# A change to a kernel

A Trainium2 kernel in Tile for eight cores. Each change is traced through the code before it is run; then its result is given, and at the end why.

## The inputs

From the reference program:

~~~python
kernel_name = 'mk_prb_d2_jaxref_r4_139f95'
~~~

The reference program's inputs, by name, type and shape, before any split over the cores:

~~~text
L0_attn_x: bfloat16 [4, 1024, 256]
L0_attn_W_qkv: bfloat16 [256, 768]
L0_attn_b_qkv: bfloat16 [768]
L0_attn_W_out: bfloat16 [256, 256]
L0_attn_b_out: bfloat16 [256]
L0_ffn_Wq: bfloat16 [256, 256]
L0_ffn_routers: bfloat16 [255, 256]
L0_ffn_leaf_keys: bfloat16 [256, 256]
L0_ffn_leaf_values: bfloat16 [256, 256]
L0_ffn_Wout_w: bfloat16 [256, 256]
L0_ffn_Wout_b: bfloat16 [256]
L1_attn_W_kqv: bfloat16 [256, 768]
L1_attn_b_kqv: bfloat16 [768]
L1_attn_W_o: bfloat16 [256, 256]
L1_attn_b_o: bfloat16 [256]
L1_ffn_router_w: bfloat16 [256, 8]
L1_ffn_gate_w: bfloat16 [8, 256, 256]
L1_ffn_up_w: bfloat16 [8, 256, 256]
L1_ffn_down_w: bfloat16 [8, 256, 256]
L1_ffn_shared_gate_w: bfloat16 [256, 512]
L1_ffn_shared_up_w: bfloat16 [256, 512]
L1_ffn_shared_down_w: bfloat16 [512, 256]
~~~

## The kernel

This version passes the check below.

~~~python
import ml_dtypes
import numpy as np
from concourse import mybir, bass
from concourse.libnrt import PhysicalAddress, get_dma_mask_from_physical, logical_to_physical_core_id
F32 = mybir.dt.float32
BF = mybir.dt.bfloat16
ACT = mybir.ActivationFunctionType
ALU = mybir.AluOpType
AX = mybir.AxisListType
POOL = mybir.EngineType.Pool
def input_shard_spec():
    return {"L0_attn_x": (("core_a", "core_b"), None, None)}
def _bf(a):
    return np.ascontiguousarray(a).astype(ml_dtypes.bfloat16)
def _phys(arm, rank):
    lg = arm.logical - arm.logical % 8 + rank
    return logical_to_physical_core_id(lg, arm.node_id_4, trn_type="TRN2")
def kernel(tc, ins, outs):
    nc = tc.nc
    out = outs[0]
    I = {k: v for k, v in ins.items()}
    par = nc.sync.partition_id() & 1
    kap = np.arange(128)
    mask_np = np.zeros((2, 128, 2, 128), np.float32)
    for p in range(2):
        for q in range(2):
            mask_np[p, :, q] = ((2 * kap + q)[:, None] <= (2 * kap + p)[None, :])
    sel_np = np.zeros((128, 4), np.float32)
    for r in range(4):
        sel_np[32 * r + 16, r] = 1.0
    pm_np = np.zeros((128, 2), np.float32)
    for m in range(2):
        pm_np[:, m] = ((kap // 16) % 2 == m)
    big = 2.0 ** 60
    ap_np = np.zeros((128, 16, 32), np.float32)
    bp_np = np.zeros((128, 16, 32), np.float32)
    ng_np = np.zeros((128, 4), np.float32)
    for t in range(128):
        ap_np[t, :, 16 + t % 8] = 1.0
        bp_np[t, :, 16:24] = -big
        bp_np[t, :, 16 + t % 8] = 0.0
    for r in range(4):
        for a in range(4):
            ng_np[32 * r + a, a] = -1.0
    s4_np = np.zeros((128, 32), np.float32)
    for p_ in range(128):
        s4_np[p_, 4 * (p_ // 16) + (p_ % 16) // 4] = 1.0
    m4_np = (kap[:, None] % 4 == np.arange(4)[None, :]).astype(np.float32)
    cons_np = np.concatenate([np.eye(128), s4_np, m4_np, ng_np, sel_np, pm_np, ap_np[:, 0, 16:32], bp_np[:, 0, 16:32]], 1)
    d_con = nc.inline_tensor(_bf(cons_np), "c_con")
    d_mask = nc.inline_tensor(_bf(mask_np), "c_mask")
    d_cT = nc.dram_tensor("cT_scratch", [2, 8, 256], BF, kind="Internal")
    from contextlib import ExitStack
    with ExitStack() as es:
        P = es.enter_context
        cp = P(tc.sbuf_pool(name="const", bufs=1))
        wk = P(tc.sbuf_pool(name="work", bufs=2))
        def ct(shape, dt, name):
            return cp.tile(shape, dt, name=name)
        con = ct([128, 206], BF, "con")
        nc.scalar.dma_start(out=con[:], in_=d_con[:, :])
        xt = ct([128, 4, 256], BF, "xt")
        gat = [ct([128, 4, 2, 2, 256], BF, f"gat{h}") for h in range(2)]
        for h in range(2):
            for b in range(4):
                (nc.vector if 4 * h + b >= 5 else nc.gpsimd).memset(gat[h][:, b], 0.0)
        xv = I["L0_attn_x"][:, :, :].rearrange("o (j i q) d -> q i (o j) d", q=2, i=128)
        for h in range(2):
            nc.sync.dma_start(out=xt[:, 2 * h:2 * h + 2], in_=xv[bass.ds(par, 1), :, 2 * h:2 * h + 2].rearrange("o i j d -> (o i) j d"))
        ident = con[:, 0:128]
        sel4 = con[:, 128:160]
        m4 = con[:, 160:164]
        negd = con[:, 164:168]
        sel = con[:, 168:172]
        pmb = con[:, 172:174]
        def load_w(name, cols, kb, eng):
            t = ct([128, kb, cols], BF, "w_" + name)
            eng.dma_start(out=t[:], in_=I[name][:, :].rearrange("(k p) c -> p k c", p=128))
            return t
        rout = ct([128, 2, 256], BF, "rout")
        nc.vector.memset(rout[:, 1, :], 0.0)
        nc.scalar.dma_start(out=rout[:, 0, :], in_=I["L0_ffn_routers"][0:128, :])
        nc.scalar.dma_start(out=rout[0:127, 1, :], in_=I["L0_ffn_routers"][128:255, :])
        Wq = load_w("L0_ffn_Wq", 256, 2, nc.scalar)
        Wqkv = load_w("L0_attn_W_qkv", 768, 2, nc.sync)
        bqkv = ct([1, 768], BF, "bqkv")
        nc.scalar.dma_start(out=bqkv[:], in_=I["L0_attn_b_qkv"][:].rearrange("(o n) -> o n", o=1))
        lval = load_w("L0_ffn_leaf_values", 256, 2, nc.sync)
        Wow = load_w("L0_ffn_Wout_w", 256, 2, nc.sync)
        WoutP = ct([128, 4, 256], BF, "WoutP")
        for c in range(2):
            nc.sync.dma_start(out=WoutP[64 * c:64 * c + 64], in_=I["L0_attn_W_out"][:, :].rearrange("(q p) c -> p q c", p=64))
        bo0 = ct([128, 256], BF, "bo0")
        nc.sync.dma_start(out=bo0[:], in_=I["L0_attn_b_out"][:].rearrange("(o n) -> o n", o=1).broadcast_to([128, 256]))
        bo1 = ct([128, 256], BF, "bo1")
        nc.sync.dma_start(out=bo1[:], in_=I["L0_ffn_Wout_b"][:].rearrange("(o n) -> o n", o=1).broadcast_to([128, 256]))
        Wkqv = load_w("L1_attn_W_kqv", 768, 2, nc.sync)
        bkqv = ct([128, 6], BF, "bkqv")
        nc.sync.dma_start(out=bkqv[:], in_=I["L1_attn_b_kqv"][:].rearrange("(m p) -> p m", p=128))
        bk, bv = bkqv[:, 0:2], bkqv[:, 4:6]
        mask = ct([128, 2, 128], BF, "mask")
        nc.sync.dma_start(out=mask[:], in_=d_mask[bass.ds(par, 1), :, :, :].rearrange("o p q c -> (o p) q c"))
        rw = load_w("L1_ffn_router_w", 8, 2, nc.sync)
        sgw = load_w("L1_ffn_shared_gate_w", 512, 2, nc.sync)
        suw = load_w("L1_ffn_shared_up_w", 512, 2, nc.sync)
        sdw = load_w("L1_ffn_shared_down_w", 256, 4, nc.sync)
        gw, uw, dw = [], [], []
        for e in range(8):
            for lst, nm in ((gw, "L1_ffn_gate_w"), (uw, "L1_ffn_up_w"), (dw, "L1_ffn_down_w")):
                t = ct([128, 2, 256], BF, f"{nm}_{e}")
                nc.sync.dma_start(out=t[:], in_=I[nm][e, :, :].rearrange("(k p) c -> p k c", p=128))
                lst.append(t)
        Wo = ct([128, 4, 256], BF, "Wo")
        wo_v = I["L1_attn_W_o"][:, :].rearrange("(m r v d) c -> r d m v c", m=2, r=4, v=2)
        bo = ct([1, 256], BF, "bo")
        nc.sync.dma_start(out=bo[:], in_=I["L1_attn_b_o"][:].rearrange("(o n) -> o n", o=1))
        WoN = load_w("L1_attn_W_o", 256, 2, nc.sync)
        halfneg = ct([128, 4], F32, "halfneg")
        nc.vector.memset(halfneg[:], -0.5)
        ones = ct([1, 128], BF, "ones")
        nc.vector.memset(ones[:], 1.0)
        zrow = ct([1, 512], BF, "zrow")
        nc.vector.memset(zrow[:], 0.0)
        An, Bn, Vn, mxp = [], [], [], []
        for i in range(2):
            for lst, nm, c0 in ((An, "An", 174), (Bn, "Bn", 190)):
                t = ct([128, 16, 32], BF, f"{nm}{i}")
                nc.vector.tensor_copy(t[:, :, 16:32], con[:, c0:c0 + 16].unsqueeze(1).broadcast_to([128, 16, 16]))
                lst.append(t)
            t = ct([128, 16, 32], BF, f"Vn{i}")
            nc.vector.memset(t[:], 0.0)
            nc.vector.memset(t[:, :, 16:17], 1.0)
            Vn.append(t)
            t = ct([128, 4, 32], BF, f"mx{i}")
            nc.vector.memset(t[:], 0.0)
            mxp.append(t)
        pm = ct([128, 2], F32, "pm")
        nc.vector.tensor_copy(pm[:], pmb)
        nc.vector.memset(Wo[:], 0.0)
        for r in range(4):
            for m in range(2):
                nc.sync.dma_start(out=Wo[32 * r:32 * r + 16, 2 * m:2 * m + 2, :], in_=wo_v[r, :, m])
        x1 = ct([128, 4, 256], F32, "x1")
        xnT = ct([128, 4, 2, 128], BF, "xnT")
        x1T = [ct([128, 2, 256], BF, f"x1T{h}") for h in range(2)]
        xall = [ct([128, 2, 2, 256], BF, f"xall{h}") for h in range(2)]
        KT = [ct([128, 2, 4, 128], BF, f"KT{h}") for h in range(2)]
        QE = [ct([128, 2, 2, 256], BF, f"QE{h}") for h in range(2)]
        V = [ct([128, 4, 16, 32], BF, f"V{h}") for h in range(2)]
        res = [ct([128, 2, 256], BF, f"res{h}") for h in range(2)]
        On = [ct([128, 4, 256], BF, f"Onh{h}") for h in range(2)]
        lall = ct([128, 2, 4, 8], F32, "lall")
        cc = P(tc.collective(replica_groups=[list(range(8))], sems=4,
                             shared_outs=[t[:] for t in xall] + [t[:] for t in gat]))
        def layernorm(src, dst, tiles, nm):
            n = len(tiles)
            st = wk.tile([128, n, 6], F32, name="st" + nm, tag="st")
            mv = wk.tile([128, n, 2], F32, name="mv" + nm, tag="mv")
            rs = wk.tile([128, n], F32, name="rs" + nm, tag="rs")
            ve = wk.tile([128, n], F32, name="ve" + nm, tag="ve")
            for a, j in enumerate(tiles):
                nc.vector.bn_stats(st[:, a, :], src[:, j, :])
                nc.vector.bn_aggr(mv[:, a, :], st[:, a, :])
            nc.vector.tensor_scalar(ve[:], mv[:, :, 1], 1e-5, None, ALU.add)
            nc.gpsimd.tensor_tensor(rs[:], ve[:], halfneg[:, 0:n], ALU.pow)
            for a, j in enumerate(tiles):
                nc.vector.tensor_scalar(dst[:, a, :], src[:, j, :], mv[:, a, 0:1], rs[:, a:a + 1],
                                        ALU.subtract, ALU.mult)
        psum = P(tc.psum_pool(name="psum", bufs=1))
        def s_unit():
            return psum.tile([128, 2, 512], F32, name="S", tag="S", bufs=2)
        def pt(shape, dt, name, tag):
            return psum.tile(shape, dt, name=name, tag=tag)
        alt = [0]
        def galt():
            alt[0] += 1
            return "GA" if alt[0] % 2 else "GB"
        def transposed(src, nm, tag):
            t = pt([128, 2, 256], BF, "tp" + nm, tag)
            for a in range(2):
                for b in range(2):
                    nc.tensor.transpose(t[:, b, a * 128:(a + 1) * 128], src[:, a, b * 128:(b + 1) * 128], ident)
            s = ct([128, 2, 256], BF, "T" + nm)
            nc.scalar.copy(s[:], t[:])
            return s
        def fold(lt, rhs, nm, tag):
            o = ct([128, 2, 256], BF, nm)
            gp = pt([128, 2, 256], F32, "f" + nm, tag)
            for a in range(2):
                for k in range(2):
                    nc.tensor.matmul(gp[:, a, :], lt[:, k, a * 128:(a + 1) * 128], rhs[:, k, :], start=(k == 0), stop=(k == 1))
            nc.scalar.copy(o[:], gp[:])
            return o
        wv = Wqkv[:].rearrange("p k (h c) -> p k h c", c=48)
        bv3 = bqkv[:].rearrange("o (h c) -> o h c", c=48)
        def l0_ln(H):
            xn = wk.tile([128, 2, 256], BF, name="xn", tag="xn")
            layernorm(xt, xn, [2 * H, 2 * H + 1], "a")
            return xn
        def l0_xt(H, a, xn, gt):
            j = 2 * H + a
            tp = pt([128, 2, 128], BF, "xtp", gt())
            for k in range(2):
                nc.tensor.transpose(tp[:, k, :], xn[:, a, k * 128:(k + 1) * 128], ident)
            nc.scalar.copy(xnT[:, j], tp[:])
        def l0_gate(H, a, gt, g):
            j = 2 * H + a
            zp = pt([128, 256], F32, "zp", gt())
            for k in range(2):
                nc.tensor.matmul(zp[:], xnT[:, j, k, :], FV["G"][:, k, :], start=(k == 0), stop=(k == 1))
            nc.scalar.activation(g[:, a], zp[:], ACT.Tanh, scale=0.5)
        def l0_qkv(H, a, gt):
            j = 2 * H + a
            XT = []
            for n3, dst in enumerate((An[a], Bn[a], Vn[a])):
                qp = pt([128, 16, 16], F32, "qp", gt())
                c0 = 16 * n3
                for k in range(2):
                    nc.tensor.matmul(qp[:], xnT[:, j, k, :], wv[:, k, :, c0:c0 + 16], start=(k == 0), stop=False)
                nc.tensor.matmul(qp[:], ones[:], bv3[:, :, c0:c0 + 16], start=False, stop=True)
                nc.scalar.copy(dst[:, :, 0:16], qp[:])
                T = wk.tile([128, 32, 16], BF, name=f"XT{n3}", tag=f"XT{n3}")
                nc.vector.transpose(T[:].rearrange("p t h -> p h t"), dst[:])
                XT.append(T[:].rearrange("p t h -> p (t h)"))
            return XT
        def l0_max(H, a, XT, gt):
            AT, BT, VT = XT
            mx = mxp[a]
            Vg = wk.tile([128, 4, 4, 32], BF, name="Vg", tag="Vg")
            for rp in range(2):
                S1 = s_unit()
                for tb in range(4):
                    for c in range(2):
                        cs = slice(128 * tb + 64 * c, 128 * tb + 64 * c + 64)
                        for q in range(2):
                            r = 2 * rp + q
                            nc.tensor.matmul(S1[64 * c:64 * c + 64, q, 64 * tb:64 * tb + 64], AT[32 * r:32 * r + 32, cs],
                                             BT[32 * r:32 * r + 32, cs], start=True, stop=True, tile_position=(32 * r, 64 * c))
                for tb in range(4):
                    for q in range(2):
                        r = 2 * rp + q
                        nc.tensor.matmul(S1[:, q, 256 + 32 * tb:288 + 32 * tb], VT[32 * r:32 * r + 32, 128 * tb:128 * tb + 128],
                                         ident[32 * r:32 * r + 32, 32 * r:32 * r + 32], start=True, stop=True, tile_position=(32 * r, 0))
                with nc.allow_low_precision("bf16 row max"):
                    nc.vector.tensor_reduce(mx[:, 2 * rp:2 * rp + 2, 0:4], S1[:, :, 0:256].rearrange("p r (b c) -> p r b c", c=64), AX.X, ALU.max)
                nc.scalar.copy(Vg[:, 2 * rp:2 * rp + 2], S1[:, :, 256:384].rearrange("p r (b c) -> p r b c", c=32))
            mtp = pt([128, 128], BF, "mtp", gt())
            nc.tensor.transpose(mtp[:], mx[:].rearrange("p r c -> p (r c)"), ident)
            mxT = wk.tile([128, 128], BF, name="mxT", tag="mxT")
            nc.vector.tensor_copy(mxT[:], mtp[:])
            return Vg, mxT
        def l0_exp(H, a, XT, mxT):
            AT, BT, VT = XT
            Pm = wk.tile([128, 4, 4, 128], BF, name="Pm", tag="Pm")
            for rp in range(2):
                S2 = s_unit()[:].rearrange("p r (b c) -> p r b c", c=128)
                for tb in range(4):
                    cs = slice(128 * tb, 128 * tb + 128)
                    for q in range(2):
                        r = 2 * rp + q
                        nc.tensor.matmul(S2[:, q, tb, :], BT[32 * r:32 * r + 32, cs], AT[32 * r:32 * r + 32, cs],
                                         start=True, stop=False, tile_position=(32 * r, 0))
                    for q in range(2):
                        r = 2 * rp + q
                        nc.tensor.matmul(S2[:, q, tb, :], negd[32 * r:32 * r + 32, tb:tb + 1].broadcast_to([32, 128]),
                                         mxT[32 * r:32 * r + 32, :], start=False, stop=True, tile_position=(32 * r, 0))
                nc.scalar.activation(Pm[:, 2 * rp:2 * rp + 2], S2, ACT.Exp, scale=0.25)
            return Pm
        def l0_tree(H, th):
            f = wk.tile([128, 2, 256, 2], F32, name="f", tag="f", bufs=1)
            nc.vector.tensor_scalar(f[:, :, :, 1], th[:], 0.5, 0.5, ALU.mult, ALU.add)
            nc.vector.tensor_scalar(f[:, :, :, 0], th[:], -0.5, 0.5, ALU.mult, ALU.add)
            def outer(nm, n, k, lo, hi, dt=F32):
                o = wk.tile([128, 2, n * k], dt, name=nm, tag=nm)
                nc.vector.tensor_tensor(o[:].rearrange("p a (n k) -> p a n k", k=k), lo.unsqueeze(3).broadcast_to([128, 2, n, k]), hi, ALU.mult)
                return o
            def lev(l):
                return f[:, :, (1 << l) - 1:(2 << l) - 1, :]
            def flat(l):
                return lev(l).rearrange("p a n b -> p a (n b)")
            P67 = outer("P67", 128, 2, flat(6), lev(7))
            P45 = outer("P45", 32, 2, flat(4), lev(5))
            P23 = outer("P23", 8, 2, flat(2), lev(3))
            P01 = outer("P01", 2, 2, flat(0), lev(1))
            P47 = outer("P47", 64, 4, P45[:], P67[:].rearrange("p a (n k) -> p a n k", k=4))
            P03 = outer("P03", 4, 4, P01[:], P23[:].rearrange("p a (n k) -> p a n k", k=4))
            return outer("lpb", 16, 16, P03[:], P47[:].rearrange("p a (n k) -> p a n k", k=16), BF)
        def l0_lpt(H, lpb, gt):
            lpT = wk.tile([128, 2, 2, 128], BF, name="lpT", tag="lpT")
            ltp = pt([128, 2, 2, 128], BF, "ltp", gt())
            for a in range(2):
                for k in range(2):
                    nc.tensor.transpose(ltp[:, a, k, :], lpb[:, a, k * 128:(k + 1) * 128], ident)
            nc.scalar.copy(lpT[:], ltp[:])
            return lpT
        def l0_back(H, a, Pm, Vg, lpT):
            j = 2 * H + a
            O0 = pt([128, 4, 4, 32], F32, "O0", "O")
            for r in range(4):
                for tb in range(4):
                    nc.tensor.matmul(O0[:, r, tb, 0:17], Pm[:, r, tb, :], Vg[:, r, tb, 0:17], start=True, stop=True)
            R0 = wk.tile([128, 16], F32, name="R0", tag="R0")
            nc.vector.reciprocal(R0[:].rearrange("p (r b) -> p r b", r=4), O0[:, :, :, 16])
            R4 = wk.tile([128, 16, 4], F32, name="R4", tag="R4")
            nc.vector.tensor_tensor(R4[:], R0[:].unsqueeze(2).broadcast_to([128, 16, 4]), m4.unsqueeze(1).broadcast_to([128, 16, 4]), ALU.mult)
            On4 = wk.tile([128, 16, 4, 16], BF, name="On4", tag="On4")
            for c in range(2):
                gs = slice(8 * c, 8 * c + 8)
                nc.vector.tensor_tensor(On4[:, gs], O0[:].rearrange("p r b d -> p (r b) d")[:, gs, 0:16].unsqueeze(2).broadcast_to([128, 8, 4, 16]),
                                        R4[:, gs].unsqueeze(3).broadcast_to([128, 8, 4, 16]), ALU.mult)
            CT = pt([128, 8, 32], F32, "CT", "O")
            for g8 in range(8):
                for c in range(2):
                    nc.tensor.matmul(CT[64 * c:64 * c + 64, g8, :], On4[:, 8 * c + g8].rearrange("p h d -> p (h d)"), sel4, start=True, stop=True,
                                     tile_position=(0, 64 * c))
            cT = wk.tile([128, 64, 4], BF, name="cT", tag="cT")
            nc.scalar.copy(cT[:].rearrange("p t h -> p (t h)"), CT[:].rearrange("p b c -> p (b c)"))
            apt = s_unit()
            aps = [apt[:, 0, 0:256], apt[:, 1, 0:256]]
            for k in range(2):
                for c in range(2):
                    nc.tensor.matmul(aps[c][64 * c:64 * c + 64, :], lpT[:, a, k, 64 * c:64 * c + 64], FV["Vp"][:, k, :], start=(k == 0), stop=False,
                                     tile_position=(0, 64 * c))
            for hq in range(4):
                for c in range(2):
                    nc.tensor.matmul(aps[c][64 * c:64 * c + 64, :], cT[64 * c:64 * c + 64, :, hq], WoutP[64 * c:64 * c + 64, hq, :],
                                     start=False, stop=(hq == 3), tile_position=(64 * c, 64 * c))
            for c in range(2):
                nc.vector.tensor_tensor(x1[64 * c:64 * c + 64, j, :], aps[c][64 * c:64 * c + 64, :], xb[64 * c:64 * c + 64, j, :], ALU.add)
        def l0_end(H, gt):
            xm = wk.tile([128, 2, 256], BF, name="xm", tag="xm")
            layernorm(x1, xm, [2 * H, 2 * H + 1], "b")
            for a in range(2):
                tp = pt([128, 2, 128], BF, "xtp2", gt())
                for k in range(2):
                    nc.tensor.transpose(tp[:, k, :], xm[:, a, k * 128:(k + 1) * 128], ident)
                nc.scalar.copy(x1T[H][:, :, a * 128:(a + 1) * 128], tp[:])
            for arm in tc.SwitchCoreId([POOL], n=512):
                r = arm.logical % 8
                me = int(arm) % 128
                nsem = 0
                for peer in (r, r ^ 1):
                    ph = _phys(arm, peer)
                    pa = PhysicalAddress.from_phys(ph)
                    mk = get_dma_mask_from_physical(me, ph)
                    cc.remote_dma(xall[H][:, r % 2], x1T[H][:], remote_sem=cc.sems[H], pid=pa.pnc,
                                  routing_id=pa.rid, dma_engine_mask=mk)
                    nsem += bin(get_dma_mask_from_physical(ph, me)).count("1")
                cc.wait_inc(cc.sems[H], nsem, acquire=[xall[H][:]])
        FV = {}
        def prep_gate():
            rT = transposed(rout, "rT", "GA")
            FV["G"] = fold(Wq, rT, "G", "O")
        def prep_leaf():
            lT = transposed(lval, "lT", "GA")
            wT = transposed(Wow, "wT", "O")
            FV["Vp"] = fold(lT, wT, "Vp", "GA")
        def layer0(H, xn, gt, first):
            l0_xt(H, 0, xn, gt)
            XT0 = l0_qkv(H, 0, gt)
            if first:
                prep_gate()
            l0_xt(H, 1, xn, gt)
            th = wk.tile([128, 2, 256], F32, name="th0", tag="th0")
            for a in range(2):
                l0_gate(H, a, gt, th)
            V0, m0 = l0_max(H, 0, XT0, gt)
            lpb = l0_tree(H, th)
            XT1 = l0_qkv(H, 1, gt)
            P0 = l0_exp(H, 0, XT0, m0)
            if first:
                prep_leaf()
            V1, m1 = l0_max(H, 1, XT1, gt)
            lpT = l0_lpt(H, lpb, gt)
            P1 = l0_exp(H, 1, XT1, m1)
            l0_back(H, 0, P0, V0, lpT)
            l0_back(H, 1, P1, V1, lpT)
            l0_end(H, gt)
        def l1_kv(H, gt):
            for i in range(4):
                l1_kv_piece(H, i, gt)
        def l1_kv_piece(H, i, gt):
            if i < 2:
                m = i
                kp = pt([128, 512], F32, "kp", gt())
                for k in range(2):
                    nc.tensor.matmul(kp[:], Wkqv[:, k, m * 128:(m + 1) * 128], xall[H][:, :, k, :], start=(k == 0), stop=(k == 1))
                nc.scalar.activation(KT[H][:, m].rearrange("p (c q) i -> p q c i", q=2), kp[:].rearrange("p (q c i) -> p q c i", q=2, c=2), ACT.Identity, bias=bk[:, m:m + 1])
            else:
                vp = pt([128, 2, 256], F32, "vp", gt())
                for c in range(2):
                    kb = 2 * (i - 2) + c
                    for k in range(2):
                        nc.tensor.matmul(vp[:, c], xall[H][:, c, k, 128 * (i - 2):128 * (i - 2) + 128], Wkqv[:, k, 512:768], start=(k == 0), stop=(k == 1))
                nc.scalar.copy(V[H][:, 2 * (i - 2):2 * (i - 2) + 2, :, 0:16], vp[:].rearrange("p c (h d) -> p c h d", d=16))
        bqf = ct([128, 2], F32, "bqf")
        def l1_q(H, gt):
            for m in range(2):
                qp = pt([128, 256], F32, "qp1", gt())
                for k in range(2):
                    nc.tensor.matmul(qp[:], Wkqv[:, k, 256 + m * 128:256 + (m + 1) * 128], x1T[H][:, k, :], start=(k == 0), stop=(k == 1))
                for v in range(2):
                    nc.vector.tensor_scalar(QE[H][:, m, v], qp[:], bqf[:, m:m + 1], pm[:, v:v + 1], ALU.add, ALU.mult)
        cbcs = [None, None]
        def l1_router(H, gt):
            l1_router_b(H, l1_router_a(H, gt), gt)
        def l1_router_a(H, gt):
            comb = wk.tile([128, 2, 8], BF, name="comb", tag="comb")
            for a in range(2):
                lp = pt([128, 8], F32, "lp", gt())
                for k in range(2):
                    nc.tensor.matmul(lp[:], x1T[H][:, k, a * 128:(a + 1) * 128], rw[:, k, :], start=(k == 0), stop=(k == 1))
                lg = wk.tile([128, 8], F32, name="lg", tag="lg")
                nc.vector.tensor_copy(lg[:], lp[:])
                t8 = wk.tile([128, 8], F32, name="t8", tag="t8")
                nc.vector.max(t8[:], lg[:])
                ng = wk.tile([128, 1], F32, name="ng", tag="ng")
                nc.vector.tensor_scalar(ng[:], t8[:, 0:1], -1.0, None, ALU.mult)
                ex = wk.tile([128, 8], F32, name="ex", tag="ex")
                sm = wk.tile([128, 1], F32, name="sm1", tag="sm1")
                nc.scalar.activation(ex[:], lg[:], ACT.Exp, bias=ng[:], accum_out=sm[:])
                nc.vector.reciprocal(sm[:], sm[:])
                nc.vector.scalar_tensor_tensor(ex[:], lg[:], t8[:, 1:2], ex[:], ALU.is_ge, ALU.mult)
                nc.vector.tensor_scalar(comb[:, a, :], ex[:], sm[:], None, ALU.mult)
            return comb
        def l1_router_b(H, comb, gt):
            ctp = pt([8, 256], BF, "ctp1", gt())
            for a in range(2):
                nc.tensor.transpose(ctp[:, a * 128:(a + 1) * 128], comb[:, a, :], ident)
            cTs = wk.tile([8, 256], BF, name="cTs", tag="cTs")
            nc.vector.tensor_copy(cTs[:], ctp[:])
            nc.sync.dma_start(out=d_cT[H], in_=cTs[:])
            cbc = wk.tile([128, 8, 256], BF, name="cbc", tag="cbc")
            nc.sync.dma_start(out=cbc[:], in_=d_cT[H].unsqueeze(0).broadcast_to([128, 8, 256]))
            cbcs[H] = cbc
        Ys = [None, None]
        blocks = [[(sgw, suw, None, sdw, f, f) for f in range(4)] +
                  [(gw[e], uw[e], e, dw[e], f, f) for e in range(8) for f in range(2)] for _ in range(2)]
        xs_c = {}
        def start_y(H):
            Ys[H] = pt([128, 2, 256], F32, "Y", "Y")
            nc.tensor.matmul(Ys[H][:], zrow[:, 0:128], zrow[:], start=True, stop=False)
        pend = []
        def moe_up(H, gt):
            gwt, uwt, e, dwt, fb, kd = blocks[H].pop(0)
            xu = x1T[H]
            if e is not None:
                if (H, e) not in xs_c:
                    xs = wk.tile([128, 2, 256], BF, name="xs", tag="xs", bufs=4)
                    nc.gpsimd.tensor_tensor(xs[:], x1T[H][:], cbcs[H][:, e, :].unsqueeze(1).broadcast_to([128, 2, 256]), ALU.mult)
                    xs_c[H, e] = xs
                xu = xs_c[H, e]
            gu = pt([128, 2, 256], F32, "gu", gt())
            for k in range(2):
                nc.tensor.matmul(gu[:, 0, :], gwt[:, k, fb * 128:(fb + 1) * 128], x1T[H][:, k, :], start=(k == 0), stop=(k == 1))
            for k in range(2):
                nc.tensor.matmul(gu[:, 1, :], uwt[:, k, fb * 128:(fb + 1) * 128], xu[:, k, :], start=(k == 0), stop=(k == 1))
            th = wk.tile([128, 256], BF, name="th", tag="th", bufs=4)
            nc.scalar.activation(th[:], gu[:, 0, :], ACT.Tanh, scale=0.5)
            sg = wk.tile([128, 256], BF, name="sg", tag="sg", bufs=4)
            nc.vector.scalar_tensor_tensor(sg[:], th[:], 1.0, gu[:, 0, :], ALU.add, ALU.mult)
            hh = wk.tile([128, 256], BF, name="hh", tag="hh", bufs=4)
            nc.vector.scalar_tensor_tensor(hh[:], gu[:, 1, :], 0.5, sg[:], ALU.mult, ALU.mult)
            pend.append((H, hh, dwt, kd))
        def moe_down():
            H, hh, dwt, kd = pend.pop(0)
            if Ys[H] is None:
                start_y(H)
            for a in range(2):
                nc.tensor.matmul(Ys[H][:, a, :], hh[:, a * 128:(a + 1) * 128], dwt[:, kd, :], start=False, stop=False)
        def units_of(H):
            prs = [(H, 0), (H, 2)] + ([(0, 0), (0, 2)] if H else [])
            return [(H, u, n, KH, kk, rp, 128 if (KH == H and kk) else 0, n == len(prs) - 1)
                    for u in range(4) for n, (KH, kk) in enumerate(prs) for rp in range(2)]
        def emit_s(st):
            H, u, n, KH, kk, rp, q0, last = st
            m, v = u // 2, u % 2
            S = s_unit()[:].rearrange("p r (c q) -> p r c q", c=2)
            for c in range(2):
                for q in range(2):
                    r = 2 * rp + q
                    nc.tensor.matmul(S[:, q, c, q0:256], KT[KH][32 * r:32 * r + 32, m, kk + c],
                                     QE[H][32 * r:32 * r + 32, m, v, q0:256], start=True, stop=True, tile_position=(32 * r, 0))
            Pt = wk.tile([128, 2, 512], BF, name="Pt", tag="Pt", bufs=5)
            Pa = Pt[:].rearrange("p r (c q) -> p r c q", c=2)
            nc.scalar.activation(Pa[:, :, :, q0:256], S[:, :, :, q0:256], ACT.Exp, scale=0.25, bias=shift[:])
            if KH == H:
                pv = Pa[:, :, :, q0:q0 + 128]
                nc.vector.tensor_tensor(pv, pv, mask[:].unsqueeze(1).broadcast_to([128, 2, 2, 128]), ALU.mult)
            return Pa
        Os = {}
        def emit_av(st, Pas):
            H, u, n, KH, kk, rp, q0, last = st
            m, v = u // 2, u % 2
            if n == 0:
                Os[H, u] = pt([128, 256], F32, "O", "O")
            O = Os[H, u]
            for c in range(2):
                qc = q0
                for r in range(4):
                    nc.tensor.matmul(O[32 * r:32 * r + 32, qc:256], V[KH][:, kk + c, 8 * m + 2 * r + v, :],
                                     Pas[r // 2][:, r % 2, c, qc:256], start=(n == 0 and c == 0), stop=(last and c == 1), tile_position=(0, 32 * r))
        def norm(H, u):
            OT = wk.tile([128, 8, 32], F32, name="OT", tag="OT")
            nc.vector.transpose(OT[:].rearrange("p b d -> p (b d)"), Os[H, u][:])
            nc.gpsimd.tensor_copy(lall[:, H, u], OT[:, :, 16])
            R = wk.tile([128, 8], F32, name="R", tag="R")
            nc.vector.reciprocal(R[:], OT[:, :, 16])
            Nb = wk.tile([128, 8, 32], BF, name="Nb", tag="Nb")
            nc.vector.tensor_tensor(Nb[:], OT[:], R[:].unsqueeze(2).broadcast_to([128, 8, 32]), ALU.mult)
            nc.vector.transpose(On[H][:, u], Nb[:].rearrange("p b d -> p (b d)"))
        def finish(H):
            Y = Ys[H]
            for u in range(4):
                for a in range(2):
                    nc.tensor.matmul(Y[:, a, :], On[H][:, u, a * 128:(a + 1) * 128], Wo[:, u, :], start=False, stop=False)
            nc.tensor.matmul(Y[:], zrow[:, 0:128], zrow[:], start=False, stop=True)
            for a in range(2):
                nc.vector.tensor_tensor(res[H][:, a, :], Y[:, a, :], x1b[:, 2 * H + a, :], ALU.add)
            for arm in tc.SwitchCoreId([POOL], n=512):
                r = arm.logical % 8
                me = int(arm) % 128
                ph = _phys(arm, 0)
                pa = PhysicalAddress.from_phys(ph)
                mk = get_dma_mask_from_physical(me, ph)
                for a in range(2):
                    cc.remote_dma(gat[H][:, r // 2, a, r % 2], res[H][:, a], remote_sem=cc.sems[2 + H], pid=pa.pnc,
                                  routing_id=pa.rid, dma_engine_mask=mk)
                if r == 0:
                    n = sum(2 * bin(get_dma_mask_from_physical(_phys(arm, q), me)).count("1") for q in range(8))
                    cc.wait_inc(cc.sems[2 + H], n, acquire=[gat[H][:]])
            ov = out[:, :, :].rearrange("b (j i p) d -> i b j (p d)", p=2, i=128)
            for a, eng in ((0, nc.sync), (1, nc.scalar if H else nc.sync)):
                eng.dma_start(out=ov[:, :, 2 * H + a, :], in_=gat[H][:, :, a].rearrange("i b p d -> i b (p d)"))
        shift = ct([128, 1], F32, "shift")
        nc.vector.memset(shift[:], -24.0)
        xn0 = l0_ln(0)
        xn1 = l0_ln(1)
        xb = ct([128, 4, 256], F32, "xb")
        bo01 = ct([128, 256], F32, "bo01")
        nc.gpsimd.tensor_tensor(bo01[:], bo0[:], bo1[:], ALU.add)
        for h in range(2):
            nc.gpsimd.tensor_tensor(xb[:, 2 * h:2 * h + 2], xt[:, 2 * h:2 * h + 2], bo01[:].unsqueeze(1).broadcast_to([128, 2, 256]), ALU.add)
        yg = [0]
        def gt0():
            yg[0] += 1
            return "GB" if yg[0] % 2 else "Y"
        layer0(0, xn0, gt0, True)
        tc.keep_in_program_order(nc.vector.tensor_copy(bqf[:], bkqv[:, 2:4]))
        b2 = ct([128, 256], F32, "b2")
        x1b = x1
        b2p = pt([128, 256], F32, "b2p", "GB")
        nc.tensor.matmul(b2p[:], ones[:], bo[:], start=True, stop=False)
        for m in range(2):
            nc.tensor.matmul(b2p[:], bv[:, m:m + 1].broadcast_to([128, 128]), WoN[:, m, :], start=False, stop=(m == 1))
        nc.scalar.copy(b2[:], b2p[:])
        nc.gpsimd.tensor_tensor(x1b[:, 0:2], x1[:, 0:2], b2[:].unsqueeze(1).broadcast_to([128, 2, 256]), ALU.add)
        for h in range(2):
            nc.gpsimd.memset(V[h][:], 0.0)
            nc.gpsimd.memset(V[h][:, :, :, 16:17], 1.0)
        layer0(1, xn1, lambda: "GA", False)
        with tc.manual_schedule(engines={mybir.EngineType.PE}):
            gb = lambda: "GB"
            kp = s_unit()
            for m in range(2):
                for k in range(2):
                    nc.tensor.matmul(kp[:, m], Wkqv[:, k, m * 128:(m + 1) * 128], xall[0][:, :, k, :], start=(k == 0), stop=(k == 1))
                nc.scalar.activation(KT[0][:, m].rearrange("p (c q) i -> p q c i", q=2), kp[:, m].rearrange("p (q c i) -> p q c i", q=2, c=2),
                                     ACT.Identity, bias=bk[:, m:m + 1])
            cmb = l1_router_a(0, gb)
            vp = s_unit()[:].rearrange("p b (c d) -> p (b c) d", c=2)
            for kb in range(4):
                for k in range(2):
                    nc.tensor.matmul(vp[:, kb], xall[0][:, kb % 2, k, 128 * (kb // 2):128 * (kb // 2) + 128], Wkqv[:, k, 512:768], start=(k == 0), stop=(k == 1))
            nc.scalar.copy(V[0][:, :, :, 0:16], vp.rearrange("p k (h d) -> p k h d", d=16))
            qp = s_unit()[:, :, 0:256]
            for m in range(2):
                for k in range(2):
                    nc.tensor.matmul(qp[:, m], Wkqv[:, k, 256 + m * 128:256 + (m + 1) * 128], x1T[0][:, k, :], start=(k == 0), stop=(k == 1))
                for v in range(2):
                    nc.vector.tensor_scalar(QE[0][:, m, v], qp[:, m], bqf[:, m:m + 1], pm[:, v:v + 1], ALU.add, ALU.mult)
            nc.gpsimd.tensor_tensor(x1b[:, 2:4], x1[:, 2:4], b2[:].unsqueeze(1).broadcast_to([128, 2, 256]), ALU.add)
            us = units_of(0) + units_of(1)
            nu = len(us)
            extra = {}
            extra[1] = [lambda: l1_router_b(0, cmb, gb)]
            for i in range(4):
                extra[4 + 2 * i] = [lambda i=i: l1_kv_piece(1, i, galt)]
            extra.setdefault(11, []).append(lambda: l1_q(1, galt))
            cm1 = []
            extra.setdefault(13, []).append(lambda: cm1.append(l1_router_a(1, galt)))
            extra.setdefault(16, []).append(lambda: l1_router_b(1, cm1[0], galt))
            Pts = {0: emit_s(us[0]), 1: emit_s(us[1])}
            nblk = 0.0
            cur = 0
            lastav = None
            for i in range(nu + 2):
                for f in extra.pop(i, []):
                    f()
                nblk += 40.0 / nu
                up = 0
                if nblk >= 1 - 1e-6:
                    nblk -= 1
                    if not blocks[cur] and cur == 0 and i >= 20:
                        while pend:
                            moe_down()
                        finish(0)
                        cur = 1
                    if blocks[cur]:
                        moe_up(cur, galt if i > 3 else gb)
                        up = 1
                if i + 2 < nu:
                    Pts[i + 2] = emit_s(us[i + 2])
                if i >= 2 and i % 2 == 0:
                    st = us[i - 1]
                    emit_av(st, [Pts.pop(i - 2), Pts.pop(i - 1)])
                    if st[7]:
                        norm(st[0], st[1])
                while len(pend) > (1 if up else 0):
                    moe_down()
            while blocks[1]:
                moe_up(1, galt)
                if len(pend) > 1:
                    moe_down()
            while pend:
                moe_down()
            for k in sorted(extra):
                for f in extra[k]:
                    f()
            finish(1)
~~~

## The check

Each version is built for the chip and then run in the instruction-level simulator with its race detector on. The run must end, and the outputs must be finite and agree with the reference within bounds. A version can fail by a data race, a semaphore race, a deadlock, NaN or inf, wrong values, a read of memory that it has not written, or a refusal by the build. The simulator fills memory that was never written with NaN and refuses most reads of bytes that still belong to an earlier tile. Tile gives a tile its slot at its first write; tiles of one tag take their slots in the order in which the code first writes them, while other ready work may be reordered; a deadlock over slots is found when the kernel is built.

## Change 1, to the kernel above

~~~diff
--- before.py
+++ after.py
@@ -32,6 +32,7 @@
     for m in range(2):
         pm_np[:, m] = ((kap // 16) % 2 == m)
     big = 2.0 ** 60
+    LO, HI = 1e-31, 1e31
     ap_np = np.zeros((128, 16, 32), np.float32)
     bp_np = np.zeros((128, 16, 32), np.float32)
     ng_np = np.zeros((128, 4), np.float32)
@@ -503,12 +504,59 @@
         def norm(H, u):
             OT = wk.tile([128, 8, 32], F32, name="OT", tag="OT")
             nc.vector.transpose(OT[:].rearrange("p b d -> p (b d)"), Os[H, u][:])
-            nc.gpsimd.tensor_copy(lall[:, H, u], OT[:, :, 16])
+            nc.vector.tensor_copy(lall[:, H, u], OT[:, :, 16])
             R = wk.tile([128, 8], F32, name="R", tag="R")
             nc.vector.reciprocal(R[:], OT[:, :, 16])
             Nb = wk.tile([128, 8, 32], BF, name="Nb", tag="Nb")
             nc.vector.tensor_tensor(Nb[:], OT[:], R[:].unsqueeze(2).broadcast_to([128, 8, 32]), ALU.mult)
             nc.vector.transpose(On[H][:, u], Nb[:].rearrange("p b d -> p (b d)"))
+        def exact(H):
+            nm = wk.tile([128, 2, 128], BF, name="nm", tag="Vg")
+            nc.vector.tensor_scalar(nm[:], mask[:], big, -big, ALU.mult, ALU.add)
+            for u in range(4):
+                m, v = u // 2, u % 2
+                O = Os[H, u] = pt([128, 256], F32, "O", "O")
+                for a in range(2):
+                    keys = [(KH, kk) for KH in range(H + 1) for kk in range(4) if KH < H or kk < 2 * a + 2]
+                    n = len(keys)
+                    for r in range(4):
+                        S = s_unit()[:].rearrange("p r (c k) -> p (r c) k", k=128)
+                        for i, (KH, kk) in enumerate(keys):
+                            dg = KH == H and kk // 2 == a
+                            nc.tensor.matmul(S[:, i], QE[H][32 * r:32 * r + 32, m, v, a * 128:a * 128 + 128],
+                                             KT[KH][32 * r:32 * r + 32, m, kk], start=True, stop=not dg, tile_position=(32 * r, 0))
+                            if dg:
+                                nc.tensor.matmul(S[:, i], nm[:, kk % 2], ident, start=False, stop=True)
+                        mxr = wk.tile([128, 1], F32, name="mxr", tag="R0")
+                        nc.vector.tensor_reduce(mxr[:], S[:, 0:n], AX.XY, ALU.max)
+                        nc.vector.tensor_scalar(mxr[:], mxr[:], -0.25, None, ALU.mult)
+                        Pq = wk.tile([128, 8, 128], BF, name="Pq", tag="Pm")
+                        nc.scalar.activation(Pq[:, 0:n], S[:, 0:n], ACT.Exp, scale=0.25, bias=mxr[:])
+                        tp = pt([128, 8, 128], BF, "Ptp", "GA")
+                        for i in range(n):
+                            nc.tensor.transpose(tp[:, i], Pq[:, i], ident)
+                        Pk = wk.tile([128, 8, 128], BF, name="Pk", tag="Pm")
+                        nc.vector.tensor_copy(Pk[:, 0:n], tp[:, 0:n])
+                        for i, (KH, kk) in enumerate(keys):
+                            nc.tensor.matmul(O[32 * r:32 * r + 32, a * 128:a * 128 + 128], V[KH][:, kk, 8 * m + 2 * r + v, :],
+                                             Pk[:, i], start=(i == 0), stop=(i == n - 1), tile_position=(0, 32 * r))
+                norm(H, u)
+        def guard(H, gt):
+            lv = lall[:, H].rearrange("p u b -> p (u b)")
+            ok = wk.tile([128, 32], F32, name="ok", tag="ok")
+            nc.vector.tensor_scalar(ok[:], lv, LO, None, ALU.is_ge)
+            nc.vector.scalar_tensor_tensor(ok[:], lv, HI, ok[:], ALU.is_le, ALU.mult)
+            cnt = wk.tile([128, 1], BF, name="cnt", tag="cnt")
+            with nc.allow_low_precision("counts up to 32"):
+                nc.vector.tensor_reduce(cnt[:], ok[:], AX.X, ALU.add)
+            cp_ = pt([1, 1], F32, "cp", gt())
+            nc.tensor.matmul(cp_[:], cnt[:], onec[:], start=True, stop=True)
+            ci = wk.tile([1, 1], mybir.dt.int32, name="ci", tag="ci")
+            nc.vector.tensor_copy(ci[:], cp_[:])
+            E = mybir.EngineType
+            c = nc.values_load(ci[0:1, 0:1], engines=[E.PE, E.Activation, E.DVE, E.Pool], min_val=0, max_val=4096)
+            with tc.If(c < 4096, preferred_fallthrough_block=False):
+                exact(H)
         def finish(H):
             Y = Ys[H]
             for u in range(4):
@@ -533,6 +581,8 @@
             for a, eng in ((0, nc.sync), (1, nc.scalar if H else nc.sync)):
                 eng.dma_start(out=ov[:, :, 2 * H + a, :], in_=gat[H][:, :, a].rearrange("i b p d -> i b (p d)"))
         shift = ct([128, 1], F32, "shift")
+        onec = ct([128, 1], BF, "onec")
+        nc.vector.memset(onec[:], 1.0)
         nc.vector.memset(shift[:], -24.0)
         xn0 = l0_ln(0)
         xn1 = l0_ln(1)
@@ -604,6 +654,7 @@
                     if not blocks[cur] and cur == 0 and i >= 20:
                         while pend:
                             moe_down()
+                        guard(0, galt)
                         finish(0)
                         cur = 1
                     if blocks[cur]:
@@ -627,4 +678,5 @@
             for k in sorted(extra):
                 for f in extra[k]:
                     f()
+            guard(1, galt)
             finish(1)
~~~

### Trace

1. The hunks in order:
   - `LO, HI = 1e-31, 1e31` are host constants.
   - `norm` moves the copy of `OT[:, :, 16]` into `lall` from GpSimd to VectorE.
   - `exact(H)` is new. It uses SBUF tags `Vg`, `R0`, `Pm` and, through `norm`, `OT`, `R`, `Nb`, and PSUM tags `O`, `S`, `GA`.
   - `guard(H, gt)` is new. It uses new tags `ok`, `cnt`, `ci`, one PSUM tile from `gt()`, a register load on four engines and a `tc.If`.
   - `onec` is a new [128,1] constant.
   - `guard(0, galt)` precedes `finish(0)`, and `guard(1, galt)` precedes `finish(1)`.

2. The moved copy. `OT` is an SBUF F32 tile written by a VectorE transpose, and the copy reads it on VectorE. Tile tracks that read after write and supplies the semaphore. `lall` is [128,2,4,8]; `lall[:, H, u]` is [128,8], the shape of `OT[:, :, 16]`. In the old code nothing read `lall`; `guard` now does. Each of u = 0..3 fills 8 values, so the 32 values of one H are all written if four `norm` calls precede the guard.

3. Do four norms precede `guard(0)`? `units_of(0)` gives 4*2*2 = 16 units and `units_of(1)` gives 32, so nu = 48. `emit_av` on even i takes units i-2 and i-1. At i = 4, units 2 and 3 end u = 0; at i = 16, units 14 and 15 end u = 3. `nblk` grows by 0.8333 per trip. The 20th block of H = 0 pops at i = 23, where 24*0.8333 = 20 within the tolerance. At i = 24 the sum is 0.833 and nothing happens. At i = 25 it passes 1, `blocks[0]` is empty and i >= 20, so the guard runs. All of `lall[:, 0]` is written.

4. Is an `O` tile open at i = 25, given that `exact` takes tag `O` with one buffer? Units 16..23 are (H=1, u=0). Their `emit_av` trips are i = 18, 20, 22 and 24, and the last calls `norm(1, 0)`. The next `O` starts at i = 26. At i = 25 the slot has been fully read, so `exact(0)` gets it without a cycle. Had the guard landed on 19 to 23, this would have been a slot cycle; the count rules it out.

5. Other slots at i = 25. `pend` is drained before the guard, and `gu` tiles in GA and GB have their readers issued. `Ys[0]` keeps bank Y, which the guard does not touch. `S` holds units 25 and 26, whose Exp reads are already emitted, so both slots release. `Pt` tiles for 24, 25 and 26 stay live in SBUF, 3 of 5 buffers, and the body uses no `Pt`. PSUM remains 2*2 banks for S plus O, Y, GA and GB, which is 8. `Ptp` is 8*128*2 = 2048 bytes, one bank.

6. `guard(1)` comes after the loop. The last `emit_av` is at i = 48 with units 46 and 47, ending u = 3 of H = 1. `Ys[1]` is open, `pend` is empty and `extra` has been popped. The tags are free as in step 5.

7. The guard's arithmetic. `ok` is 1 where LO <= l <= HI. `cnt` counts to at most 32 in BF16, exact, under `allow_low_precision`. The matmul takes `cnt` [128,1] and `onec` [128,1] into a [1,1] F32 tile: 128*32 = 4096 when all are in range. VectorE copies PSUM to an int32 SBUF tile, one tensor input from PSUM, which is legal. `onec` is set by a memset before any guard call, and `shift` still gets its own memset.

8. Which way does the branch go? The weights are exp(0.25*s - 24), about 4e-11 for small scores, far inside 1e-31..1e31. Column 16 of `V` is 1, so l is their sum, and the causal diagonal keeps at least one term. OT places query columns on all 128 partitions, so no unwritten lane is counted. The sum is 4096 and the body is skipped unless scores are extreme.

9. The body must still build and be right if taken. Scores: lhsT `QE` is [32,128], rhs `KT` is [32,128], so S[query, key]. The mask matmul gives out[query, key] = nm[key, query], with nm 0 or -2^60, which matches `mask` on key partitions. For a = 0, kk = 0 and 1 are diagonal; for a = 1, kk = 2 and 3 are. n is 2 or 4 for H = 0, and 6 or 8 for H = 1; 8*128 F32 fills both S banks.

10. Do the `start` flags in one S bank clash? The Trainium skill's PSUM page says a first matmul clears bits for the whole bank in its quadrants, not data. Each key's group, with its mask matmul, closes before the next `start=True`, so no open sum is lost. In `O`, r selects separate quadrants, and the a = 0 columns finish before a = 1 starts in that quadrant. That suspicion closes.

11. Row tiles: within one S tile all score matmuls use row group r, and the mask matmul spans all rows, overlapping it. The page's collision concerns different row tiles running at once; the overlap shares array rows, and MATMULs complete in program order. The next r uses the other S slot.

12. Slots in the body: `Pq` and `Pk` alternate over two `Pm` slots, each 2048 bytes within 4096. The next `Pq` waits only for the earlier transposes. `nm` takes 512 of `Vg`'s 1024 bytes, and `mxr` fits `R0`. GpSimd has no operation there, so no PSUM operand reaches it. New SBUF is a few hundred padded bytes.

13. Control flow: the register is loaded on PE, ACT, DVE and Pool, and every body instruction is on PE, ACT or DVE. `On[H]` is written before the branch and perhaps again inside it; `finish` reads it after. Tile orders both. How the builder combines `tc.If` with `manual_schedule` on PE is not in the printed lines.

14. Weighing: no fault is found. The riskiest access is the `O` slot taken by `exact(0)`, closed by `norm(1, 0)` at i = 24, before the guard at i = 25. The remaining doubt is the build of the conditional block. The forecast is a pass.

Verdict before the run: it passes the check (chance of passing: 75 in 100).

### Result

The version passed the check.

## Why change 1 passed

A near version deadlocked:

~~~text
concourse.bass_interp.DeadlockException: Deadlock detected!
Tile xs_7149 (needed by I-7150, InstTensorTensor from kernel.py::451) is waiting for a slot of tag 'xs' (without tag= or offset=, a tile's tag is its name) of pool 'work' (bufs=4); all of that tag's slots are held by xs_6913, xs_6972, xs_7032, xs_7100.
Tile Pq_5046 (needed by I-5034, BassTileConditionalBlock from kernel.py::558) is waiting for a slot of tag 'Pt' of pool 'work' (bufs=5); only 3 of that tag's slots are held (by Pt_4952, Pt_4981, Pt_4991), but this control-flow block can't start until as many are free as its body uses.
[cut]
~~~

From that version to this one:

~~~diff
--- before.py
+++ after.py
@@ -512,5 +512,5 @@
             nc.vector.transpose(On[H][:, u], Nb[:].rearrange("p b d -> p (b d)"))
         def exact(H):
-            nm = wk.tile([128, 2, 128], BF, name="nm", tag="sg", bufs=4)
+            nm = wk.tile([128, 2, 128], BF, name="nm", tag="Vg")
             nc.vector.tensor_scalar(nm[:], mask[:], big, -big, ALU.mult, ALU.add)
             for u in range(4):
@@ -528,13 +528,13 @@
                             if dg:
                                 nc.tensor.matmul(S[:, i], nm[:, kk % 2], ident, start=False, stop=True)
-                        mxr = wk.tile([128, 1], F32, name="mxr", tag="ng")
+                        mxr = wk.tile([128, 1], F32, name="mxr", tag="R0")
                         nc.vector.tensor_reduce(mxr[:], S[:, 0:n], AX.XY, ALU.max)
                         nc.vector.tensor_scalar(mxr[:], mxr[:], -0.25, None, ALU.mult)
-                        Pq = wk.tile([128, 8, 128], BF, name="Pq", tag="Pt", bufs=5)
+                        Pq = wk.tile([128, 8, 128], BF, name="Pq", tag="Pm")
                         nc.scalar.activation(Pq[:, 0:n], S[:, 0:n], ACT.Exp, scale=0.25, bias=mxr[:])
                         tp = pt([128, 8, 128], BF, "Ptp", "GA")
                         for i in range(n):
                             nc.tensor.transpose(tp[:, i], Pq[:, i], ident)
-                        Pk = wk.tile([128, 8, 128], BF, name="Pk", tag="Pt", bufs=5)
+                        Pk = wk.tile([128, 8, 128], BF, name="Pk", tag="Pm")
                         nc.vector.tensor_copy(Pk[:, 0:n], tp[:, 0:n])
                         for i, (KH, kk) in enumerate(keys):
~~~

The passing result rests on which slots the `tc.If` block needs when it starts. The rule comes from the near version's message, which says of tag `Pt` that this control-flow block can't start until as many slots are free as its body uses.

At i = 25, when `guard(0, galt)` runs, `Pts` still holds units 24, 25 and 26. Trip 24 emitted unit 26, and `emit_av` had popped only up to unit 23. Their readers, `emit_av` at i = 26 for units 24 and 25 and at i = 28 for unit 26, stand after the block. With `Pq` and `Pk` on tag `Pt`, the block saw 3 of 5 slots held (Pt_4952, Pt_4981, Pt_4991) and so 2 free. Its body makes 64 tiles of that tag. The held slots wait for a reader behind the block and the block waits for the slots. The `xs` line of the message is likely backlog behind that block.

`tag="Pm"` removes the cycle. The last readers of the earlier `Pm` tiles are the O0 matmuls in `l0_back`, and those of `R0` are also there, all before the block.

The body's PSUM tags are free too. `norm(1, 0)` at i = 24 reads the open `O`, and the Exp of units 25 and 26 is already emitted for `S`. By `guard(1, galt)` every `Pt` tile has been popped.

On a chip. No chip run of this version is shown, and a pass in the simulator leaves that open.

The trace in hindsight. The forecast was right. Step 5 came nearest with "3 of 5 buffers, and the body uses no `Pt`", but did not say why it matters. Step 12 checked the `Pm`, `Vg` and `R0` slots only for their sizes and their use inside the body. Steps 4 and 5 looked at what is live at i = 25 for `O`, `S` and `Pt`, but no step asked whether the slots of `Pm`, `Vg` and `R0` are free when the block starts, so the protection of `Pm` was found only in part.

Step 4 is false in "19 to 23": the guard stands before `emit_av` in a trip, so trip 24 would also meet the open `O`, giving 19 to 24.

The result settles step 13's doubt about building `tc.If` under `manual_schedule`. Step 8 rests on an estimate of the scores. No printed run shows the body being executed.

To carry over. When a conditional block is added in the middle of a software pipeline, check for each tag its body uses which tiles are live at the block's entry and whether their last readers come before or after it.
